# A change to a kernel

A Trainium2 kernel in Tile. Each change is traced through the code before it is run; then its result is given, and at the end why.

## The inputs

From the reference program:

~~~python
kernel_name = 'mk_macaron_d2_jaxref_r8_8c9dd1'
~~~

The reference program's inputs, by name, type and shape:

~~~text
L0_attn_x: float32 [4, 512, 128]
L0_attn_W_qkv: float32 [128, 3072]
L0_attn_RF: float32 [16, 64, 64]
L0_attn_W_out: float32 [1024, 128]
L0_attn_b_out: float32 [128]
L0_ffn_w_gate: float32 [16, 128]
L0_ffn_w1_e: float32 [16, 64, 128]
L0_ffn_w3_e: float32 [16, 64, 128]
L0_ffn_w2_e: float32 [16, 128, 64]
L0_ffn_w1_s: float32 [128, 128]
L0_ffn_w3_s: float32 [128, 128]
L0_ffn_w2_s: float32 [128, 128]
L1_attn_w_qkv: float32 [128, 3072]
L1_attn_w_o: float32 [1024, 128]
L1_attn_log_p: float32 [16, 1, 1]
L1_attn_log_a: float32 [16, 1, 1]
L1_attn_w1: float32 [32, 32]
L1_attn_b1: float32 [32]
L1_attn_w2: float32 [32, 16]
L1_attn_b2: float32 [16]
L1_ffn_Wg: float32 [128, 512]
L1_ffn_bg: float32 [512]
L1_ffn_Wu: float32 [128, 512]
L1_ffn_bu: float32 [512]
L1_ffn_Wd: float32 [512, 128]
L1_ffn_bd: float32 [128]
L1_ffn_Wq: float32 [128, 512]
L1_ffn_keys: float32 [4, 64, 2, 64]
L1_ffn_down_embed: float32 [512, 128]
L1_ffn_up_embed: float32 [512, 128]
~~~

## The kernel

This version passes the check below. Parts that the changes do not touch are left out, as marked.

~~~python
from contextlib import ExitStack
import numpy as np
import concourse.bass as bass
import concourse.tile as tile
from concourse import mybir
from concourse._compat import with_exitstack
from concourse.masks import make_identity
FP = mybir.dt.float32
AF = mybir.ActivationFunctionType
ALU = mybir.AluOpType
AX = mybir.AxisListType
PSUM = bass.MemoryType.PSUM
DRAM = bass.MemoryType.DRAM
P = 128
NB, SEQ, DIM = 4, 512, 128
NT = NB * SEQ // P
BT = SEQ // P
H, DH = 16, 64
NHP = H // 2
EPS_LN = 1e-5
NE, FE = 16, 64
NG = 4
NCH = NE * FE // P
PH, NK, TK, NX = 4, 64, 8, 512
NXC = NX // P
NEAR, NFAR = TK * NK, TK * TK
ALL = NEAR + NFAR
GQ = 8
XTOP = SEQ - GQ
RW = 640
KW = XTOP + P
GW = XTOP + 20
TW = XTOP + 72
ORDERED = {getattr(mybir.EngineType, e) for e in ("PE", "DVE", "Activation", "Pool")}
MASKED = -1.0e30
LOWEST = -3.0e38
TAKEN = -2.9e38
def bc(ap, axis, n):
    shape = list(ap.shape)
    shape.insert(axis, n)
    return ap.unsqueeze(axis).to_broadcast(shape)
# ... lines 42 to 47 stand in the diff
        nc = self.nc
        const = ctx.enter_context(tc.tile_pool(name="const", bufs=1, reuse_waits="tile"))
        self.const = const
        self.xs, self.pinned = [], False
        self.tokens()
        self.ident = const.tile([P, P], FP, tag="ident", name="ident")
        make_identity(nc, self.ident)
        self.nhalf = const.tile([P, BT], FP, tag="nhalf", name="nhalf")
        nc.vector.memset(self.nhalf, -0.5)
    def tokens(self):
        x_tok = self.t["x"].flatten_outer_dims()
        for i in range(NT):
# ... lines 60 to 63 left out
    def load(self, pool, name, shape, src, eng=None):
        w = pool.tile(shape, FP, tag=name, name=name)
        ins = (eng or self.nc.sync).dma_start(w, src)
        if self.pinned:
            self.tc.keep_in_program_order(ins)
        return w
# ... lines 70 to 74 left out
    def norm_T(self, blk, sb, ps, ps_tag, keep=None):
# ... lines 76 to 88 left out
    def norm_T_apply(self, blk, sb, ps, ps_tag, stats, keep=None, bufs=2):
        nc = self.nc
        mv, rs = stats
        pt = ps.tile([P, SEQ], FP, tag=ps_tag, name="ln_pt")
        for i in range(BT):
            if keep is None:
                xn = sb.tile([P, DIM], FP, tag="ln_xn", name="ln_xn")
            else:
                xn = keep[:, i, :DIM]
# ... lines 98 to 101 left out
        xT = sb.tile([P, SEQ], FP, tag="ln_xT", name="ln_xT", bufs=bufs)
        nc.scalar.copy(xT, pt)
        return xT
    def norm_stats(self, i, sb):
        nc = self.nc
        st = sb.tile([P, 6], FP, tag="lt_st", name="lt_st")
        mv = sb.tile([P, 2], FP, tag="lt_mv", name="lt_mv")
        nc.vector.bn_stats(st, self.xs[i])
        nc.vector.bn_aggr(mv, st)
        rs = sb.tile([P, 1], FP, tag="lt_rs", name="lt_rs")
        nc.gpsimd.tensor_scalar(rs, mv[:, 1:2], EPS_LN, None, ALU.add)
        nc.gpsimd.tensor_tensor(rs, rs, self.nhalf[:, 0:1], ALU.pow)
        return mv, rs
    def norm_apply(self, i, sb, stats):
        mv, rs = stats
# ... lines 117 to 126 stand in the diff
        nc = self.nc
        d = sd.tile([NE, SEQ], FP, tag="rows", name="rows")
        for a, rows in parts:
            nc.sync.dma_start(d[rows, :], a)
        w = sb.tile([P, NE // 2, SEQ], FP, tag="spread", name="spread")
        for o in range(2):
            at = d[o::2, :]
            at = bass.AP(at.tensor, at.offset, [[0, DH], *at.ap])
            nc.sync.dma_start(w[o * DH : (o + 1) * DH], at)
        return w
    def residual(self, i, psum, scale):
        self.nc.vector.scalar_tensor_tensor(self.xs[i], psum, scale, self.xs[i], ALU.mult, ALU.add)
# ... lines 139 to 147 left out
    def moe(self, between=None):
        nc, tc = self.nc, self.tc
        with (
            tc.tile_pool(name="m_sb", bufs=2, reuse_waits="tile") as sb,
            tc.tile_pool(name="m_d", bufs=2, space=DRAM) as sd,
            tc.tile_pool(name="m_ps", bufs=5, space=PSUM, reuse_waits="tile") as ps,
            tc.tile_pool(name="m_ps1", bufs=1, space=PSUM, reuse_waits="tile") as ps1,
            tc.tile_pool(name="m_po", bufs=2, space=PSUM, reuse_waits="tile") as pso,
        ):
            def gate(blk):
                xT = self.norm_T(blk, sb, ps, "mm")
                pl = ps1.tile([P, BT, NE], FP, tag="gate", name="pl")
# ... lines 160 to 209 left out
                ws = sb.tile([P, BT], FP, tag="ws", name="ws")
# ... lines 211 to 214 left out
                pc = ps1.tile([NE, SEQ], FP, tag="gate", name="pcT")
                for i in range(BT):
                    nc.tensor.transpose(pc[:, i * P : (i + 1) * P], w[:, i, :], self.ident)
                cT = sb.tile([NE, SEQ], FP, tag="cT", name="cT")
# ... lines 219 to 221 left out
                hT = sb.tile([P, NCH + 1, SEQ], FP, tag="hT", name="hT")
                for c in range(NCH + 1):
                    pg = ps.tile([P, SEQ], FP, tag="mm", name="pg")
                    nc.tensor.matmul(pg, self.w1[:, c * P : (c + 1) * P], xT, start=True, stop=True)
                    pu = ps.tile([P, SEQ], FP, tag="mm", name="pu")
# ... lines 227 to 235 left out
                    po = pso.tile([P, DIM], FP, tag="po", name="po")
# ... lines 237 to 261 left out
    def linear_fold(self, pool):
        nc, tc = self.nc, self.tc
        self.wf = wf = pool.tile([P, 2, H * DH], FP, tag="wf", name="wf")
# ... lines 265 to 268 left out
        with tc.tile_pool(name="af_ps", bufs=4, space=PSUM, reuse_waits="tile") as ps:
# ... lines 270 to 290 left out
    def linear_attn(self):
        nc, tc, wf = self.nc, self.tc, self.wf
        with (
            tc.tile_pool(name="a_w", bufs=1, reuse_waits="tile") as wp,
            tc.tile_pool(name="a_sb", bufs=2, reuse_waits="tile") as sb,
            tc.tile_pool(name="a_d", bufs=2, space=DRAM) as sd,
            tc.tile_pool(name="a_ps", bufs=5, space=PSUM, reuse_waits="tile") as ps,
            tc.tile_pool(name="a_po", bufs=3, space=PSUM, reuse_waits="tile") as pso,
# ... lines 299 to 305 left out
                xn = sb.tile([P, BT, DIM + 1], FP, tag="xn", name="xn")
# ... lines 307 to 315 left out
                        pk = ps.tile([P, SEQ], FP, tag="mm", name="pk")
# ... lines 317 to 325 left out
                    pq = ps.tile([P, SEQ], FP, tag="mm", name="pq")
# ... lines 327 to 334 left out
                    pu = pso.tile([P, n, DIM + 1], FP, tag="po", name="pu")
# ... lines 336 to 353 left out
                pd = pso.tile([P, SEQ], FP, tag="po", name="pd")
# ... lines 355 to 379 left out
                    pt = ps.tile([P, 4, P], FP, tag="mm", name="pt")
# ... lines 381 to 383 left out
                    pm = ps.tile([P, 4, DIM], FP, tag="mm", name="pm")
# ... lines 385 to 400 left out
                    py = pso.tile([P, DIM], FP, tag="po", name="py")
# ... lines 402 to 414 left out
    def peer_weights(self, pool, soon):
        t, nc = self.t, self.nc
        D = NX
        self.wg = self.load(pool, "wg", [P, D], t["Wg"])
        self.wu = self.load(pool, "wu", [P, D], t["Wu"])
        self.wd = self.load(pool, "wd", [P, D // P, DIM], t["Wd"].rearrange("(c p) o -> p c o", p=P))
        self.bg = self.load(pool, "bg", [P, D // P], t["bg"])
        self.bu = self.load(pool, "bu", [P, D // P], t["bu"])
        self.bd = self.load(pool, "bd", [P, DIM], t["bd"].partition_broadcast(P))
        nc.gpsimd.tensor_scalar(self.bd, self.bd, 0.5, None, ALU.mult)
        self.downT = self.load(pool, "downT", [P, NX], t["downT"])
        self.up = self.load(pool, "up", [P, NXC, DIM], t["up"].rearrange("(c p) o -> p c o", p=P))
        self.wsim = pool.tile([P, 2 * PH * NK], FP, tag="wsim", name="wsim")
        self.wqT = self.load(soon, "wqT", [P, PH, DIM], t["WqT"].rearrange("(c p) i -> p c i", p=P))
        self.kT = self.load(soon, "keysT", [P, PH, NK], t["keysT"])
    def peer_fold(self):
        nc, tc = self.nc, self.tc
        with tc.tile_pool(name="pf_ps", bufs=1, space=PSUM, reuse_waits="tile") as ps:
            for odd in range(2):
                r = slice(odd * NK, (odd + 1) * NK)
                pm = ps.tile([P, PH, NK], FP, tag=f"pm{odd}", name="pm")
                for k in range(PH):
                    nc.tensor.matmul(
                        pm[:, k, :], self.wqT[r, k, :], self.kT[r, k, :], start=True, stop=True
# ... lines 439 to 452 stand in the diff
                    u.stats = self.norm_T_stats(blk, sb)
                def norm(u):
                    u.xT = self.norm_T_apply(u.blk, sb, ps, "mm", u.stats, bufs=1)
                    u.hT = sb.tile([P, NXC, SEQ], FP, tag="hT", name="hT")
                    u.sP = sb.tile([P, NXC, SEQ], FP, tag="sP", name="sP")
                def quarter(u, c):
                    pq = ps.tile([P, 2 * PH * NK], FP, tag="mm", name="psim")
                    nc.tensor.matmul(
                        pq, u.xT[:, c * P : (c + 1) * P], self.wsim, start=True, stop=True
                    )
                    sim = sb.tile([P, 2, PH, NK], FP, tag="sim", name="sim", bufs=4)
                    nc.scalar.copy(sim.rearrange("p a h k -> p (a h k)"), pq)
                    u.sims.append(sim)
                    cols = slice(c * P, (c + 1) * P)
                    pg = ps.tile([P, SEQ], FP, tag="mm", name="pg")
                    nc.tensor.matmul(pg, self.wg[:, cols], u.xT, start=True, stop=True)
                    pd = ps.tile([P, SEQ], FP, tag="mm", name="pd")
                    nc.tensor.matmul(pd, self.downT[:, cols], u.xT, start=True, stop=True)
                    pu = ps.tile([P, SEQ], FP, tag="mm", name="pu")
                    nc.tensor.matmul(pu, self.wu[:, cols], u.xT, start=True, stop=True)
                    g = sb.tile([P, SEQ], FP, tag="g", name="g")
                    nc.scalar.activation(g, pg, AF.Silu, bias=self.bg[:, c : c + 1])
                    nc.scalar.activation(u.sP[:, c, :], pd, AF.Silu)
# ... lines 476 to 593 stand in the diff
                e.turn()
                d.select()
                f.norm(i - 2)
                d.heads()
                f.scores(i - 3, 0)
                e.weigh()
                e.finish()
                f.copies(i - 3, 0)
                f.turned(i - 2)
                b.take(0)
                f.scores(i - 3, 1)
                f.copies(i - 3, 1)
# ... lines 606 to 612 stand in the diff
                if 0 < blk < NB:
                    blocks[blk].quarter(part)
                f.scores(i - 3, 2)
                f.copies(i - 3, 2)
                nc.scalar.preload_act_table_set("natural_log_exp_and_others")
                b.norm8()
# ... lines 619 to 623 left out
                if part == 1 and 0 < blk + 1 < NB:
# ... lines 625 to 628 left out
    def attn_weights(self, pool, first):
# ... lines 630 to 637 left out
        for q in range(4):
            at = slice(q * H2, (q + 1) * H2)
# ... lines 640 to 686 left out
        self.near = keep.tile([4, H, TW], FP, tag="near", name="near")
        for q in range(4):
            nc.sync.dma_start(self.near[q], rows1[:, 3 - q : 3 - q + TW])
    def peer_and_scores(self, sd):
        nc, tc = self.nc, self.tc
        with (
            tc.tile_pool(name="q_1", bufs=1, reuse_waits="tile") as s1,
            tc.tile_pool(name="q_sb", bufs=2, reuse_waits="tile") as sb,
            tc.tile_pool(name="q_s", bufs=4, reuse_waits="tile") as ss,
            tc.tile_pool(name="q_ps2", bufs=2, space=PSUM, reuse_waits="tile") as ps2,
        ):
            kT = {}
            class Tile:
                def __init__(u, n):
                    u.n, (u.b, u.ib) = n, divmod(n, BT)
                    u.J = (u.ib + 1) * P
                    u.stats = self.norm_stats(n, sb)
                def norm(u):
                    u.xn = self.norm_apply(u.n, sb, u.stats)
                def turned(u, ps):
                    u.xT = self.norm_turn(u.xn, sb, ps)
# ... lines 708 to 718 left out
                        p = ps.tile([P, 2, 2, P], FP, tag="mm", name="p")
# ... lines 720 to 742 left out
                        pv = ps.tile([P, SEQ], FP, tag="mm", name="pv")
# ... lines 744 to 773 left out
            class Then:
                def __init__(u, ps):
                    u.ps = ps
                def stats(u, n):
                    if 0 <= n < NT:
                        self.tiles.append(Tile(n))
                def norm(u, n):
                    if 0 <= n < NT:
                        self.tiles[n].norm()
                def turned(u, n):
                    if 0 <= n < NT:
                        self.tiles[n].turned(u.ps)
                def rotate(u, n, s):
                    if 0 <= n < NT:
                        self.tiles[n].rotate(s, u.ps)
                def rotated(u, n, s):
                    if 0 <= n < NT:
                        self.tiles[n].rotated(s)
                def scores(u, n, t):
                    if 0 <= n < NT:
                        self.tiles[n].scores(t)
                def copies(u, n, t):
                    if 0 <= n < NT:
                        self.tiles[n].copies(t)
                def values_in(u, n):
# ... lines 799 to 811 stand in the diff
            tc.manual_schedule(engines=ORDERED),
        ):
            vs = {}
            class Pair:
                def __init__(u, unit, g0):
                    u.unit, u.t, u.g0, u.n = unit, unit.t, g0, (4, 2, 1, 1)[unit.t.ib]
                    g1 = g0 + 2 * u.n - 1
                    u.gs = [g1 - k for k in range(2 * u.n)]
                    u.q0 = unit.q0 + g1 * GQ
                    u.J = u.t.ib * P + u.q0 + GQ
# ... lines 822 to 830 stand in the diff
                            bass.AP(
                                x.tensor, x.offset, [[SEQ, 4 * H], [-4 * H * SEQ, m], [1, J]]
                            ),
                        )
# ... lines 835 to 841 stand in the diff
                    ):
                        kind = int(step > 0)
                        pitch = (SEQ, TW)[kind]
                        nc.sync.dma_start(
                            G[kind::2, :, :J],
                            bass.AP(x.tensor, x.offset, [[pitch, 4 * H], [step, m], [1, J]]),
                        )
                    u.G = [G.rearrange("p (n s) w -> p s n w", s=4)[:, s, :, :J] for s in range(4)]
                def load(u):
                    J, m = u.J, 2 * u.n
                    u.F = sf.tile([P, m, SEQ // u.n], FP, tag="F", name="F")
                    for half in range(2):
                        x = u.t.S[u.q0 + 4 * half : u.q0 + 4 * half + 4]
                        nc.sync.dma_start(
                            u.F[half::2, :, :J],
                            bass.AP(
                                x.tensor, x.offset, [[SEQ, 4 * H], [-GQ * H * SEQ, m], [1, J]]
                            ),
                        )
                def masks(u):
                    J = u.J
                    base = self.kz[:, u.off : u.off + J]
                    win = bass.AP(base.tensor, base.offset, [base.ap[0], [GQ, 2 * u.n], [1, J]])
                    nc.gpsimd.tensor_tensor(u.F[:, :, :J], u.F[:, :, :J], win, ALU.add)
                    if J < u.t.J:
                        nc.gpsimd.memset(u.F[:, :, J : u.t.J], 0.0)
                def mix1(u, busy):
                    J, n, u.busy = u.J, u.n, busy
                    ph = psh.tile([P, 4, n, SEQ // n], FP, tag="four", name="ph")
                    for x in range(4):
                        for r in range(4):
                            at = slice(32 * r, 32 * (r + 1))
                            nc.tensor.matmul(
                                ph[32 * x : 32 * (x + 1), r, :, :J],
                                self.w1s[at],
                                u.G[x ^ 1][at],
                                start=True,
# ... lines 879 to 885 stand in the diff
                        x = ht
                    nc.scalar.activation(ht, x, AF.Gelu, bias=self.b1)
                def mix2(u):
                    J = u.J
                    pf = [ps.tile([P, u.n, SEQ // u.n], FP, tag="one", name="pf") for _ in range(2)]
                    for r in range(4):
                        for c in range(2):
                            at = slice(c * DH, (c + 1) * DH)
                            nc.tensor.matmul(
                                pf[c][32 * r : 32 * (r + 1), :, :J],
                                self.w2b[at].rearrange("p h a -> p (h a)"),
                                u.ht[at, r, :, :J],
# ... lines 898 to 914 left out
                def exps(u):
                    mn, sm = u.unit.mn, u.unit.sm
                    for k, g in enumerate(u.gs):
                        F = u.F[:, k, : u.J]
                        nc.scalar.activation(
                            F,
                            F,
                            AF.Exp,
                            bias=mn[:, g : g + 1],
                            scale=-1.0,
                            accum_out=sm[:, g : g + 1],
                        )
                def turn(u):
                    nj, m = u.t.ib + 1, 2 * u.n
                    if not u.g0:
                        wT = s1.tile([P, BT * H * DH], FP, tag="wT", name="wT")
                        u.unit.wT = wT[:, : nj * H * u.unit.nq].rearrange(
                            "p (j h q) -> p j h q", j=nj, h=H
                        )
                    w, j1 = min(m, 4), 4 // min(m, 4)
                    for j0 in range(0, nj, j1):
                        js = range(j0, min(j0 + j1, nj))
                        for s0 in range(0, m, w):
                            pt = ps.tile([P, SEQ], FP, tag="one", name="pt")
                            for j in js:
                                for s in range(w):
                                    at = ((j - j0) * w + s) * P
                                    nc.tensor.transpose(
                                        pt[:, at : at + P],
                                        u.F[:, m - 1 - s0 - s, j * P : (j + 1) * P],
                                        self.ident,
                                    )
                            q = (u.g0 + s0) * GQ
                            nc.vector.tensor_copy(
                                u.unit.wT[:, js.start : js.stop, :, q : q + w * GQ].rearrange(
                                    "p j h (r q) -> p j h r q", q=2
                                ),
                                pt[:, : len(js) * w * P].rearrange(
                                    "p (j r h q) -> p j h r q", j=len(js), h=H, q=2
                                ),
                            )
            class Unit:
                def __init__(u, t, q0):
                    u.t, u.q0, u.nq = t, q0, P if t.ib < 2 else P // 2
                    u.ng = u.nq // GQ
# ... lines 960 to 966 stand in the diff
                    nc.vector.reciprocal(u.sm, u.sm)
                def norms(u):
                    pn = ps.tile([u.ng, P], FP, tag="one", name="pn")
                    nc.tensor.transpose(pn, u.sm, self.ident)
                    sT = sb.tile([u.ng, H, 2, 4], FP, tag="sT", name="sT")
                    nc.vector.tensor_copy(sT, pn.rearrange("g (r h q) -> g h q r", h=H, q=2))
                    d = sd.tile([H, u.nq], FP, tag="sd", name="sd")
# ... lines 974 to 976 left out
                    u.rn = sb.tile([P, NHP, u.nq], FP, tag="rn", name="rn")
                    for o in range(2):
                        at = d[o::2, :]
                        at = bass.AP(at.tensor, at.offset, [[0, DH], *at.ap])
                        nc.sync.dma_start(u.rn[o * DH : (o + 1) * DH], at)
# ... lines 982 to 988 stand in the diff
                            for j in range(nj):
                                for o in range(2):
                                    h = 2 * c + o
                                    nc.tensor.matmul(
                                        po[o * DH : (o + 1) * DH, c, :],
                                        vs[u.t.n - u.t.ib + j][:, h * DH : (h + 1) * DH],
# ... lines 995 to 998 left out
                        to, rn = [
                            v.rearrange("p c (g q r) -> p c g q r", q=2, r=4)
                            for v in (u.t.aT[:, :, u.q0 + x : u.q0 + x + nq], u.rn[:, :, x : x + nq])
                        ]
                        po = po.rearrange("p c (g r q) -> p c g q r", q=2, r=4)
                        nc.vector.tensor_tensor(to, po, rn, ALU.mult)
            def project(t):
                py = ps.tile([P, DIM], FP, tag="one", name="py")
                for c in range(NHP):
                    nc.tensor.matmul(
                        py,
                        t.aT[:, c, :],
                        self.awo[:, c, :],
                        start=(c == 0),
# ... lines 1013 to 1049 stand in the diff
                    if p is p.unit.parts[-1]:
                        n = max(k + 1, p.unit.end + 5)
# ... lines 1052 to 1073 stand in the diff
    n = Net(ctx, tc, t)
    aw = ctx.enter_context(tc.tile_pool(name="aw", bufs=1, reuse_waits="tile"))
    pw = ctx.enter_context(tc.tile_pool(name="pw", bufs=1, reuse_waits="tile"))
    nd = ctx.enter_context(tc.tile_pool(name="nd", bufs=1, space=DRAM))
    projections = ExitStack()
    qw = projections.enter_context(
        tc.tile_pool(name="qw", bufs=1, side="right", reuse_waits="tile")
    )
    with tc.tile_pool(name="mw", bufs=1, reuse_waits="tile") as mw:
        n.moe_weights(mw)
        with (
            tc.tile_pool(name="lw", bufs=1, reuse_waits="tile") as lw,
            tc.tile_pool(name="k_sb", bufs=1, reuse_waits="tile") as ks,
            tc.tile_pool(name="k_d", bufs=1, space=DRAM) as kd,
        ):
            def between(ps):
# ... lines 1090 to 1092 left out
                n.peer_weights(pw, mw)
# ... lines 1094 to 1096 left out
            n.linear_fold(mw)
        n.peer_fold()
        n.linear_attn()
        n.moe()
# ... lines 1101 to 1111 stand in the diff
    ang = np.outer(np.arange(SEQ, dtype=f), inv).astype(f).T
    return np.concatenate([np.cos(ang)] * 4), np.concatenate([np.sin(ang)] * 4)
def laid_out(i):
    def cat(*a):
# ... lines 1116 to 1118 left out
    a["w1T"] = cat(i["L0_ffn_w1_e"].reshape(NE * FE, DIM).T, i["L0_ffn_w1_s"].T)
    a["w3T"] = cat(i["L0_ffn_w3_e"].reshape(NE * FE, DIM).T, i["L0_ffn_w3_s"].T)
    a["w2T"] = np.concatenate(
        [i["L0_ffn_w2_e"].transpose(0, 2, 1).reshape(NE * FE, DIM), i["L0_ffn_w2_s"].T]
# ... lines 1123 to 1134 left out
    keys = i["L1_ffn_keys"].transpose(2, 0, 3, 1).reshape(PH, 2, NK, NK)
# ... lines 1136 to 1162 left out
~~~

## The check

Each version is built for the chip and then run in the instruction-level simulator with its race detector on. The run must end, and the outputs must be finite and agree with the reference within bounds. A version can fail by a data race, a semaphore race, a deadlock, NaN or inf, wrong values, a read of memory that it has not written, or a refusal by the build. The simulator fills memory that was never written with NaN and refuses most reads of bytes that still belong to an earlier tile. Tile gives a tile its slot at its first write; tiles of one tag take their slots in the order in which the code first writes them, while other ready work may be reordered; a deadlock over slots is found when the kernel is built.

## Change 1, to the kernel above

~~~diff
--- before.py
+++ after.py
@@ -42,6 +42,122 @@
 def rows(q):
     a = q % 4 * 2 * H + q // 4
     return slice(a, a + 2 * H - 1, 2)
+class Route:
+    def __init__(u, net, i, sb, ps, tag, spare=False):
+        u.net, u.nc, u.i, u.sb, u.ps, u.tag, u.spare = net, net.nc, i, sb, ps, tag, spare
+    def best(u):
+        nc, sb = u.nc, u.sb
+        u.top8 = sb.tile([P, 2, PH, TK], FP, tag="best", name="best")
+        for h in range(PH):
+            nc.vector.max(u.top8[:, 1, h, :], u.sim[:, 1, h, :])
+            nc.vector.max(u.top8[:, 0, h, :], u.sim[:, 0, h, TK:])
+    def near(u):
+        nc, sb = u.nc, u.sb
+        u.al = sb.tile([P, PH, NEAR + 2 * NFAR], FP, tag="al", name="al")
+        for h in range(PH):
+            nc.gpsimd.tensor_tensor(
+                u.al[:, h, :NEAR].rearrange("p (i j) -> p i j", j=NK),
+                bc(u.sim[:, 0, h, :TK], 2, NK),
+                bc(u.sim[:, 1, h], 1, TK),
+                ALU.add,
+            )
+    def far(u):
+        nc = u.nc
+        for k, x in enumerate((u.top8[:, 0], u.sim[:, 0, :, :TK])):
+            at = NEAR + k * NFAR
+            nc.gpsimd.tensor_tensor(
+                u.al[:, :, at : at + NFAR].rearrange("p h (i j) -> p h i j", j=TK),
+                bc(x, 3, TK),
+                bc(u.top8[:, 1], 2, TK),
+                ALU.add,
+            )
+    def tops(u, *heads):
+        if not heads[0]:
+            u.top = u.sb.tile([P, PH, TK], FP, tag="top", name="top")
+        for h in heads:
+            u.nc.vector.max(u.top[:, h, :], u.al[:, h, NEAR:])
+        if heads[-1] == PH - 1:
+            u.least = u.sb.tile([P, PH], FP, tag="least", name="least")
+            u.nc.vector.tensor_scalar(u.least, u.top[:, :, 0], -1.0, None, ALU.mult)
+    def replace(u, *heads):
+        if not heads[0]:
+            u.rep = u.sb.tile([P, PH, ALL], FP, tag="rep", name="rep", bufs=1 if u.spare else 2)
+        for h in heads:
+            u.nc.vector.match_replace(
+                u.rep[:, h, :], u.top[:, h, :], u.al[:, h, :ALL], LOWEST
+            )
+    def take(u, half):
+        for h in (2 * half, 2 * half + 1):
+            u.tops(h)
+            u.replace(h)
+    def norm8(u):
+        nc, sb = u.nc, u.sb
+        ex = sb.tile([P, PH, TK], FP, tag="ex", name="ex")
+        u.z = sb.tile([P, PH], FP, tag="z", name="z")
+        for h in range(PH):
+            nc.scalar.activation(
+                ex[:, h, :],
+                u.top[:, h, :],
+                AF.Exp,
+                bias=u.least[:, h : h + 1],
+                accum_out=u.z[:, h : h + 1],
+            )
+        nc.scalar.activation(u.z, u.z, AF.Ln)
+    def shift(u):
+        nc = u.nc
+        nc.vector.tensor_tensor(u.z, u.least, u.z, ALU.subtract)
+    def exps(u):
+        nc = u.nc
+        if u.spare:
+            u.wt = u.al[:, :, :ALL]
+        else:
+            u.wt = u.sb.tile([P, PH, ALL], FP, tag="wt", name="wt")
+        for h in range(PH):
+            nc.scalar.activation(
+                u.wt[:, h, :], u.al[:, h, :ALL], AF.Exp, bias=u.z[:, h : h + 1]
+            )
+    def select(u):
+        u.nc.vector.scalar_tensor_tensor(u.wt, u.rep, TAKEN, u.wt, ALU.is_lt, ALU.mult)
+    def heads(u):
+        nc, sb = u.nc, u.sb
+        nc.gpsimd.tensor_tensor(u.wt[:, 0:2], u.wt[:, 0:2], u.wt[:, 2:4], ALU.add)
+        u.ws = sb.tile([P, ALL + 1], FP, tag="ws", name="ws", bufs=1 if u.spare else 2)
+        nc.gpsimd.tensor_tensor(u.ws[:, :ALL], u.wt[:, 0], u.wt[:, 1], ALU.add)
+        x = u.net.xs[u.i]
+        nc.gpsimd.tensor_tensor(x, x, u.net.bd, ALU.add)
+    def last(u):
+        nc = u.nc
+        ws = u.ws
+        nc.vector.tensor_reduce(
+            ws[:, ALL : ALL + 1], ws[:, NEAR - 1 : ALL], AX.X, ALU.add
+        )
+        nc.vector.tensor_copy(ws[:, NEAR - 1 : NEAR], ws[:, ALL : ALL + 1])
+    def turn(u):
+        nc, ps = u.nc, u.ps
+        u.pw = ps.tile([P, NXC, P], FP, tag=u.tag, name="pw")
+        for c in range(NXC):
+            nc.tensor.transpose(u.pw[:, c, :], u.ws[:, c * P : (c + 1) * P], u.net.ident)
+        u.po = ps.tile([P, DIM], FP, tag=u.tag, name="po")
+        for c in range(NXC):
+            nc.tensor.matmul(
+                u.po,
+                u.hT[:, c, :],
+                u.net.wd[:, c, :],
+                start=(c == 0),
+                stop=False,
+            )
+    def weigh(u):
+        nc, sb = u.nc, u.sb
+        u.cT = sb.tile([P, NXC, P], FP, tag="cT", name="cT", bufs=1 if u.spare else 2)
+        nc.vector.tensor_tensor(u.cT, u.pw, u.sP, ALU.mult)
+    def finish(u):
+        nc = u.nc
+        for c in range(NXC):
+            nc.tensor.matmul(
+                u.po, u.cT[:, c, :], u.net.up[:, c, :], start=False, stop=(c == NXC - 1)
+            )
+    def add(u):
+        u.net.residual(u.i, u.po, 0.5)
 class Net:
     def __init__(self, ctx, tc, t):
         self.tc, self.nc, self.t = tc, tc.nc, t
@@ -117,10 +233,10 @@
         xn = sb.tile([P, DIM], FP, tag="lt_xn", name="lt_xn")
         self.nc.vector.tensor_scalar(xn, self.xs[i], mv[:, 0:1], rs, ALU.subtract, ALU.mult)
         return xn
-    def norm_turn(self, xn, sb, ps):
-        pt = ps.tile([P, P], FP, tag="mm", name="lt_pt")
+    def norm_turn(self, xn, sb, ps, tag="mm", bufs=2):
+        pt = ps.tile([P, P], FP, tag=tag, name="lt_pt")
         self.nc.tensor.transpose(pt, xn, self.ident)
-        xT = sb.tile([P, P], FP, tag="lt_xT", name="lt_xT")
+        xT = sb.tile([P, P], FP, tag="lt_xT", name="lt_xT", bufs=bufs)
         self.nc.scalar.copy(xT, pt)
         return xT
     def spread(self, sb, sd, parts):
@@ -439,14 +555,14 @@
                     )
                 dst = self.wsim.rearrange("p (k o n) -> p k o n", o=2, n=NK)
                 nc.vector.tensor_copy(dst[:, :, odd, :], pm)
-    def peer(self, then=None):
+    def peer(self, then):
         nc, tc = self.nc, self.tc
         with (
             tc.tile_pool(name="p_sb", bufs=2, reuse_waits="tile") as sb,
-            tc.tile_pool(name="p_ps", bufs=4 if then else 8, space=PSUM, reuse_waits="tile") as ps,
+            tc.tile_pool(name="p_ps", bufs=4, space=PSUM, reuse_waits="tile") as ps,
             tc.manual_schedule(engines=ORDERED),
         ):
-            blocks, state = {}, {}
+            blocks = {}
             class Block:
                 def __init__(u, blk):
                     u.blk, u.sims = blk, []
@@ -476,118 +592,22 @@
                     nc.vector.scalar_tensor_tensor(
                         u.hT[:, c, :], pu, self.bu[:, c : c + 1], g, ALU.add, ALU.mult
                     )
-            class Route:
-                def __init__(u, i):
-                    u.i, (u.blk, u.k) = i, divmod(i, BT)
-                    u.sim = blocks[u.blk].sims[u.k]
-                def best(u):
-                    u.top8 = sb.tile([P, 2, PH, TK], FP, tag="best", name="best")
-                    for h in range(PH):
-                        nc.vector.max(u.top8[:, 1, h, :], u.sim[:, 1, h, :])
-                        nc.vector.max(u.top8[:, 0, h, :], u.sim[:, 0, h, TK:])
-                def sums(u):
-                    u.al = sb.tile([P, PH, NEAR + 2 * NFAR], FP, tag="al", name="al")
-                    for h in range(PH):
-                        nc.gpsimd.tensor_tensor(
-                            u.al[:, h, :NEAR].rearrange("p (i j) -> p i j", j=NK),
-                            bc(u.sim[:, 0, h, :TK], 2, NK),
-                            bc(u.sim[:, 1, h], 1, TK),
-                            ALU.add,
-                        )
-                    for k, x in enumerate((u.top8[:, 0], u.sim[:, 0, :, :TK])):
-                        at = NEAR + k * NFAR
-                        nc.gpsimd.tensor_tensor(
-                            u.al[:, :, at : at + NFAR].rearrange("p h (i j) -> p h i j", j=TK),
-                            bc(x, 3, TK),
-                            bc(u.top8[:, 1], 2, TK),
-                            ALU.add,
-                        )
-                def take(u, half):
-                    if not half:
-                        u.top = sb.tile([P, PH, TK], FP, tag="top", name="top")
-                        u.rep = sb.tile([P, PH, ALL], FP, tag="rep", name="rep")
-                    for h in (2 * half, 2 * half + 1):
-                        nc.vector.max(u.top[:, h, :], u.al[:, h, NEAR:])
-                        nc.vector.match_replace(
-                            u.rep[:, h, :], u.top[:, h, :], u.al[:, h, :ALL], LOWEST
-                        )
-                    if half:
-                        u.least = sb.tile([P, PH], FP, tag="least", name="least")
-                        nc.vector.tensor_scalar(u.least, u.top[:, :, 0], -1.0, None, ALU.mult)
-                def norm8(u):
-                    ex = sb.tile([P, PH, TK], FP, tag="ex", name="ex")
-                    u.z = sb.tile([P, PH], FP, tag="z", name="z")
-                    for h in range(PH):
-                        nc.scalar.activation(
-                            ex[:, h, :],
-                            u.top[:, h, :],
-                            AF.Exp,
-                            bias=u.least[:, h : h + 1],
-                            accum_out=u.z[:, h : h + 1],
-                        )
-                    nc.scalar.activation(u.z, u.z, AF.Ln)
-                def shift(u):
-                    nc.vector.tensor_tensor(u.z, u.least, u.z, ALU.subtract)
-                def exps(u):
-                    u.wt = sb.tile([P, PH, ALL], FP, tag="wt", name="wt")
-                    for h in range(PH):
-                        nc.scalar.activation(
-                            u.wt[:, h, :], u.al[:, h, :ALL], AF.Exp, bias=u.z[:, h : h + 1]
-                        )
-                def select(u):
-                    wf = u.wt.rearrange("p h k -> p (h k)")
-                    nc.vector.scalar_tensor_tensor(
-                        wf, u.rep.rearrange("p h k -> p (h k)"), TAKEN, wf, ALU.is_lt, ALU.mult
-                    )
-                def heads(u):
-                    nc.gpsimd.tensor_tensor(u.wt[:, 0:2], u.wt[:, 0:2], u.wt[:, 2:4], ALU.add)
-                    u.ws = sb.tile([P, ALL + 1], FP, tag="ws", name="ws")
-                    nc.gpsimd.tensor_tensor(u.ws[:, :ALL], u.wt[:, 0], u.wt[:, 1], ALU.add)
-                    x = self.xs[u.i]
-                    nc.gpsimd.tensor_tensor(x, x, self.bd, ALU.add)
-                def last(u):
-                    ws = u.ws
-                    nc.vector.tensor_reduce(
-                        ws[:, ALL : ALL + 1], ws[:, NEAR - 1 : ALL], AX.X, ALU.add
-                    )
-                    nc.vector.tensor_copy(ws[:, NEAR - 1 : NEAR], ws[:, ALL : ALL + 1])
-                def turn(u):
-                    u.pw = ps.tile([P, NXC, P], FP, tag="mm", name="pw")
-                    for c in range(NXC):
-                        nc.tensor.transpose(u.pw[:, c, :], u.ws[:, c * P : (c + 1) * P], self.ident)
-                    hT = blocks[u.blk].hT
-                    u.po = ps.tile([P, DIM], FP, tag="mm", name="po")
-                    for c in range(NXC):
-                        nc.tensor.matmul(
-                            u.po,
-                            hT[:, c, u.k * P : (u.k + 1) * P],
-                            self.wd[:, c, :],
-                            start=(c == 0),
-                            stop=False,
-                        )
-                def weigh(u):
-                    u.cT = sb.tile([P, NXC, P], FP, tag="cT", name="cT")
-                    sP = blocks[u.blk].sP
-                    nc.vector.tensor_tensor(u.cT, u.pw, sP[:, :, u.k * P : (u.k + 1) * P], ALU.mult)
-                def finish(u):
-                    for c in range(NXC):
-                        nc.tensor.matmul(
-                            u.po, u.cT[:, c, :], self.up[:, c, :], start=False, stop=(c == NXC - 1)
-                        )
-                def add(u):
-                    self.residual(u.i, u.po, 0.5)
             blocks[0] = Block(0)
             blocks[0].norm()
             for c in range(BT):
                 blocks[0].quarter(c)
-            more = then(ps) if then else None
+            f = then(ps)
             tiles = {}
             no = type("No", (), {"__getattr__": lambda u, name: lambda *a: None})()
-            for i in range(-3, NT + (3 if then else 1)):
+            for i in range(-3, NT + 3):
                 if i + 3 < NT:
-                    tiles[i + 3] = Route(i + 3)
+                    blk, k = divmod(i + 3, BT)
+                    u = tiles[i + 3] = Route(self, i + 3, sb, ps, "mm")
+                    u.sim = blocks[blk].sims[k]
+                    u.hT, u.sP = [
+                        x[:, :, k * P : (k + 1) * P] for x in (blocks[blk].hT, blocks[blk].sP)
+                    ]
                 a, b, c, d, e = [tiles.get(i + k, no) for k in (3, 2, 1, 0, -1)]
-                f = more or no
                 blk, part = divmod(i + 4, BT)
                 c.shift()
                 c.exps()
@@ -606,7 +626,8 @@
                 a.best()
                 e.add()
                 f.stats(i - 1)
-                a.sums()
+                a.near()
+                a.far()
                 b.take(1)
                 f.rotate(i - 2, 1)
                 f.rotated(i - 2, 1)
@@ -799,13 +820,13 @@
                     if 0 <= n < NT:
                         self.tiles[n].values_in(u.ps)
             self.peer(Then)
-    def attn(self):
+    def attn(self, out):
         nc, tc = self.nc, self.tc
         with (
             tc.tile_pool(name="t_1", bufs=1, reuse_waits="tile") as s1,
             tc.tile_pool(name="t_sb", bufs=2, reuse_waits="tile") as sb,
             tc.tile_pool(name="t_f", bufs=10, reuse_waits="tile") as sf,
-            tc.tile_pool(name="t_g", bufs=3, reuse_waits="tile") as sg,
+            tc.tile_pool(name="t_e", bufs=2, reuse_waits="tile") as se,
             tc.tile_pool(name="t_d", bufs=4, space=DRAM) as sd,
             tc.tile_pool(name="t_ph", bufs=1, space=PSUM, reuse_waits="tile") as psh,
             tc.tile_pool(name="t_ps", bufs=4, space=PSUM, reuse_waits="tile") as ps,
@@ -822,9 +843,16 @@
                     u.off = XTOP - u.t.ib * P - u.q0
                 def load_hidden(u):
                     J, m = u.J, 4 * u.n
+                    w = rows4.pop(0)
+                    rows4.append(w)
                     if u.n == 1:
-                        w = fixed.pop(0)
-                        fixed.append(w)
+                        if w not in fixed:
+                            fixed.append(w)
+                            x = self.near
+                            nc.sync.dma_start(
+                                w[1::2],
+                                bass.AP(x.tensor, x.offset, [[TW, 4 * H], [0, m], [1, GW]]),
+                            )
                         x, to = u.t.S[u.q0 + 4 : u.q0 + 8], w[0::2, 0, u.off : u.off + J]
                         nc.sync.dma_start(
                             bass.AP(to.tensor, to.offset, [to.ap[0], [GW + 4, m], [1, J]]),
@@ -835,7 +863,10 @@
                         ats = [u.off + 4 * s for s in range(m)]
                         u.G = [w[:, s : s + 1, a : a + J] for s, a in enumerate(ats)]
                         return
-                    G = sg.tile([P, m, SEQ // u.n], FP, tag="G", name="G")
+                    if w in fixed:
+                        fixed.remove(w)
+                    G = w.rearrange("p m j -> p (m j)")[:, : 4 * SEQ]
+                    G = G.rearrange("p (m j) -> p m j", m=m)
                     for x, at, step in (
                         (u.t.S[u.q0 + 4 : u.q0 + 8], 0, -4 * H * SEQ),
                         (self.near[:, :, u.off :], u.off, 4),
@@ -879,7 +910,7 @@
                                 stop=True,
                                 tile_position=(32 * r, 32 * x),
                             )
-                    u.ht = sb.tile([P, 4, n, SEQ // n], FP, tag="ht", name="ht", bufs=3)
+                    u.ht = sb.tile([P, 4, n, SEQ // n], FP, tag="ht", name="ht")
                     x, ht = ph[:, :, :, :J], u.ht[:, :, :, :J]
                     if busy:
                         nc.vector.tensor_copy(ht, x)
@@ -960,7 +991,7 @@
                     u.mn = sb.tile([P, u.ng], FP, tag="mn", name="mn", bufs=3)
                     u.parts = [Pair(u, g) for g in range(0, u.ng, (8, 4, 2, 2)[t.ib])]
                 def softmax(u):
-                    u.sm = sb.tile([P, u.ng], FP, tag="sm", name="sm")
+                    u.sm = sb.tile([P, u.ng], FP, tag="sm", name="sm", bufs=2)
                     for p in u.parts:
                         p.exps()
                 def invert(u):
@@ -982,7 +1013,7 @@
                 def values(u):
                     nj, nq = u.t.ib + 1, P // 2
                     if not u.q0:
-                        u.t.aT = sb.tile([P, NHP, P], FP, tag="aT", name="aT")
+                        u.t.aT = s1.tile([P, NHP, P], FP, tag="aT", name="aT")
                     for x in range(0, u.nq, nq):
                         po = ps.tile([P, NHP, nq], FP, tag="one", name="po")
                         for c in range(NHP):
@@ -1013,37 +1044,90 @@
                         stop=(c == NHP - 1),
                     )
                 self.residual(t.n, py, 1.0)
-            fixed = [s1.tile([P, 4, GW], FP, tag=f"fixed{k}", name="fixed") for k in range(3)]
-            def fix(w):
-                x = self.near
-                for k in range(4):
-                    nc.sync.dma_start(
-                        w[1::2, k, :], bass.AP(x.tensor, x.offset, [[TW, 4 * H], [1, GW]])
-                    )
+            rows4 = [s1.tile([P, 4, GW], FP, tag=f"rows4_{k}", name="rows4") for k in range(3)]
+            fixed = []
+            class Experts(Route):
+                def __init__(u, i):
+                    Route.__init__(u, self, i, se, ps, "one", True)
+                    u.stats = self.norm_stats(i, se)
+                def norm(u):
+                    u.xn = self.norm_apply(u.i, se, u.stats)
+                def turned(u):
+                    u.xT = self.norm_turn(u.xn, se, ps, "one", 4)
+                def keys(u):
+                    pq = ps.tile([P, 2 * PH * NK], FP, tag="one", name="psim")
+                    nc.tensor.matmul(pq, u.xT, self.wsim, start=True, stop=True)
+                    u.sim = se.tile([P, 2, PH, NK], FP, tag="sim", name="sim", bufs=1)
+                    nc.scalar.copy(u.sim.rearrange("p a h k -> p (a h k)"), pq)
+                def dense(u):
+                    u.pd = pd = psh.tile([P, 4, NXC, P], FP, tag="four", name="pd")
+                    for k, w in enumerate((self.downT, self.wg, self.wu)):
+                        for c in range(NXC):
+                            nc.tensor.matmul(
+                                pd[:, k, c, :],
+                                w[:, c * P : (c + 1) * P],
+                                u.xT,
+                                start=True,
+                                stop=True,
+                            )
+                    u.sP = se.tile([P, NXC, P], FP, tag="sP", name="sP", bufs=1)
+                    u.hT = se.tile([P, NXC, P], FP, tag="hT", name="hT", bufs=1)
+                    nc.scalar.activation(u.sP, pd[:, 0], AF.Silu)
+                    for c in range(NXC):
+                        nc.scalar.activation(
+                            u.hT[:, c, :], pd[:, 1, c, :], AF.Silu, bias=self.bg[:, c : c + 1]
+                        )
+                def gate(u):
+                    for c in range(NXC):
+                        nc.vector.scalar_tensor_tensor(
+                            u.hT[:, c, :],
+                            u.pd[:, 2, c, :],
+                            self.bu[:, c : c + 1],
+                            u.hT[:, c, :],
+                            ALU.add,
+                            ALU.mult,
+                        )
+                def store(u):
+                    nc.sync.dma_start(out[u.i * P : (u.i + 1) * P, :], self.xs[u.i])
+                    stored.append(u.i)
             units = [Unit(t, q) for t in self.tiles for q in range(0, P, P if t.ib < 2 else P // 2)]
             pairs = [p for u in units for p in u.parts]
-            todo, late = {}, {}
+            todo, middle, late, stored = {}, {}, {}, []
             def at(k, f, *a):
                 todo.setdefault(k, []).append((f, a))
-            lead, lag = 2, 2
-            turns, busy = [], False
-            for k in range(-lead, len(pairs) + lag + 12):
-                n = k + lead
-                if 0 <= k < len(fixed):
-                    fix(fixed[k])
+            waiting, mixed, turns = list(pairs), {}, []
+            ready, routed, last_u = [], None, None
+            dense, busy, k = -1, False, 0
+            def load(n):
                 if n < len(pairs):
-                    p = pairs[n]
-                    p.load_hidden()
-                    p.load()
-                    if p is p.unit.parts[0] and not p.unit.q0:
-                        v = s1.tile([P, H * DH], FP, tag=f"v{p.t.ib}", name="v", bufs=2)
-                        nc.sync.dma_start(v, p.t.v)
-                        vs[p.t.n] = v
-                second = pairs[k - lag] if 0 <= k - lag < len(pairs) else None
+                    pairs[n].load_hidden()
+                    pairs[n].load()
+            def values_of(t):
+                v = s1.tile([P, H * DH], FP, tag="v", name="v", bufs=6)
+                nc.sync.dma_start(v, t.v)
+                vs[t.n] = v
+            def finished(t):
+                u = Experts(t.n)
+                at(k + 1, u.norm)
+                end(k + 1, u.turned)
+                end(k + 2, ready.append, u)
+            def end(k, f, *a):
+                late.setdefault(k, []).append((f, a))
+            def run(todo):
+                for f, a in todo.pop(k, ()):
+                    f(*a)
+            load(0)
+            load(1)
+            waiting[0].masks()
+            while len(stored) < NT:
+                if waiting and dense != k:
+                    load(len(pairs) - len(waiting) + 2)
+                second = mixed.pop(k - 2, None)
+                if second and second is second.unit.parts[0] and not second.unit.q0:
+                    values_of(second.t)
                 if second and not second.busy:
                     second.mix2()
-                for f, a in todo.pop(k, ()):
-                    f(*a)
+                run(todo)
                 if turns and turns[0][1] <= k:
                     p = turns.pop(0)[0]
                     p.turn()
@@ -1052,22 +1136,60 @@
                         at(n, p.unit.values)
                         if p.unit.q0 + p.unit.nq == P:
                             at(n + 1, project, p.t)
+                            end(n + 1, finished, p.t)
+                run(middle)
                 if second and second.busy:
                     second.mix2()
-                if 0 <= k < len(pairs):
-                    pairs[k].mix1(busy)
-                if 0 <= k + 1 < len(pairs):
-                    pairs[k + 1].masks()
-                for f, a in late.pop(k, ()):
-                    f(*a)
-                busy = second is not None and second is second.unit.parts[-1]
-                if busy:
-                    full = second.unit
+                if dense == k:
+                    last_u.dense()
+                elif waiting:
+                    p = waiting.pop(0)
+                    p.mix1(busy)
+                    mixed[k], busy = p, False
+                    if waiting:
+                        waiting[0].masks()
+                run(late)
+                full = second.unit if second and second is second.unit.parts[-1] else None
+                experts = fresh = None
+                if routed and k >= routed.soonest and (full or not waiting and not mixed):
+                    experts, routed = routed, None
+                busy = busy or full is not None or experts is not None
+                if not routed and ready:
+                    routed = fresh = ready.pop(0)
+                    fresh.soonest = k + 4
+                    fresh.keys()
+                if experts:
+                    nc.scalar.preload_act_table_set("natural_log_exp_and_others")
+                    experts.norm8()
+                if full:
                     full.softmax()
                     full.end = k
-                    late[k + 2] = [(full.invert, ())]
+                    end(k + 2, full.invert)
                     at(k + 3, full.norms)
                     turns.extend((p, k + 2) for p in full.parts)
+                if experts:
+                    u = last_u = experts
+                    dense = k + 3
+                    middle.setdefault(k + 1, []).extend(
+                        [(u.replace, (2, 3)), (u.shift, ()), (u.exps, ())]
+                    )
+                    middle[k + 4] = [(u.gate, ())]
+                    end(k + 4, u.select)
+                    end(k + 4, u.heads)
+                    end(k + 6, u.last)
+                    middle.setdefault(k + 7, []).extend(
+                        (g, ()) for g in (u.turn, u.weigh, u.finish)
+                    )
+                    end(k + 7, u.add)
+                    at(k + 11, u.store)
+                if fresh:
+                    u = fresh
+                    end(k + 1, u.near)
+                    at(k + 2, u.best)
+                    end(k + 2, u.far)
+                    end(k + 3, u.tops, 0, 1, 2, 3)
+                    end(k + 4, u.replace, 0, 1)
+                k += 1
 @with_exitstack
 def net(ctx: ExitStack, tc: tile.TileContext, t: dict, out: bass.AP):
     nc = tc.nc
@@ -1101,11 +1223,7 @@
     with tc.tile_pool(name="sd", bufs=NT, space=DRAM) as sd:
         n.peer_and_scores(sd)
         projections.close()
-        n.attn()
-    n.peer()
-    out_tok = out.flatten_outer_dims()
-    for i in range(NT):
-        (nc.sync if i % 2 else nc.scalar).dma_start(out_tok[i * P : (i + 1) * P, :], n.xs[i])
+        n.attn(out.flatten_outer_dims())
 def rope_tables():
     f = np.float32
     inv = f(1.0) / np.power(f(10000.0), np.arange(0, DH, 2, dtype=f) / f(DH))
~~~

### Trace

**Step 1. Hunks, in order.**
- New class `Route`: tiles `best`, `al`, `top`, `least`, `rep`, `ex`, `z`, `wt`, `ws`, `cT`; PSUM `pw`, `po` under `u.tag`; `spare` sets bufs 1 and aliases `wt` onto `al`.
- `norm_turn`: new `tag` and `bufs`, defaults as before.
- `peer`: `then` is required, PSUM bufs 4, old `Route` removed, `u.sim/hT/sP` bound at creation, `sums` split into `near` and `far`.
- `attn(self, out)`: pool `t_g` becomes `t_e`.
- `load_hidden`: three `rows4` tiles serve both layouts; `fixed` lists those holding constant odd rows.
- `ht` bufs 3 to 2; `sm` bufs 2; `aT` to pool `t_1`, bufs 1; `v` one tag, bufs 6.
- New `Experts`, dictionaries `todo/middle/late`, new main loop, output stores inside it.
- `net`: final `peer()` and output loop removed.

**Step 2. `Route` in `peer`.** `u.hT` is now read at creation. Can it be missing? `u.sim = blocks[blk].sims[k]` already needs `quarter(k)`, and `norm` sets `hT` and `sP` before any quarter. For route 4, made at i=1, the quarter came at i=0 (`divmod(4, 4)` gives block 1, part 0). `take(0)` runs tops(0), replace(0), tops(1), replace(1); `take(1)` ends with h=3, so `least` is written before `norm8`. `select` now takes three-dimensional views with the same elements.

**Step 3. `rows4`.** Pair j uses tile j%3. The prologue loads 0 and 1; step k loads two past the next `mix1`, and a dense step neither loads nor pops. Pair 3 reuses tile 0 after `mix1` of pair 0 is written down. Flat view: 4·524 = 2096 ≥ 2048, split as m=16 by 128 or m=8 by 256.

For n=1, `off+J = 504+8 = 512`; with s=3 the window ends at 524 = GW. Odd rows are filled by `[[TW, 4 * H], [0, m], [1, GW]]`, 64×4×524, within TW=576. The zero step is on the source, which the Trainium skill's DMA page allows. Could a later n=1 pair find stale odd rows? `fixed.remove(w)` runs when a wide pair takes the tile, and each batch has 2+4=6 wide pairs, so all three tiles are refilled. Even rows are rewritten for every pair.

**Step 4. Single and double slots of the pair path.** `ht`: `mix1` at k is read by `mix2` at k+2, and both places of `mix2` precede `mix1` at k+2. Two slots suffice.

`F`, ten slots: a first part mixed at s is turned at s+7; loads reach index +9, ten tiles, and the next load comes a step later. A dense step delays loads and never the turns, so the count does not rise.

`aT`, one slot: a four-part unit ending at E turns at E+2..E+5, values E+6, project E+7. The following two-part unit ends E+2, turns E+6 and E+7, values E+8. In general each unit's turn and end are later, so its values come at least one step after; in an equal step the project was appended first.

`v`, six slots: four of the batch remain until values at E+6. New ones come at E+1 and E+3 and then E+7, so at most six.

**Step 5. One expert at K.** `fresh` at k0: keys k0, near late k0+1, best k0+2, far late k0+2, tops late k0+3, replace(0,1) late k0+4. `soonest` is k0+4 and the check follows `run(late)`, so `norm8` has `top` and `least`.

Then middle K+1: replace(2,3), shift, exps. With `spare`, exps overwrites `al`; is `al` still needed? Both replaces have already read it. Dense K+3, gate middle K+4, select and heads late K+4, last late K+6, turn/weigh/finish middle K+7, add late K+7, store K+11.

**Step 6. The closest following expert, K+4.** Its `fresh` was at K, so replace(0,1) is also late K+4; the experts block appends select and heads before the fresh block appends replace. The single `rep` is read first.
- `sim`: next keys at least four steps later; last reader is far at +2.
- `hT`, `sP`: next dense at K+7 follows middle K+7, which reads them.
- `ws`: next heads at K+8, after turn at K+7.
- `al`: a third one is written no earlier than K+5, after heads at K+4.

`middle[k + 4] = ...` assigns rather than appends. An entry there would need an expert at K-3 or K, and spacing is at least four, so nothing is lost. `dense` and `last_u` are replaced no earlier than K+4, after K+3.

**Step 7. `lt_xT`, four slots: can projections outrun experts?** A fifth copy would wait on a dense that stands later in PE order, a deadlock. Let a batch end at E. The previous tile 3 turns into `xT` at E+8, tile 0 at E+10, tile 1 at about E+15, tile 2 at about E+24.

Tile 2 of the previous batch is taken at E+7 and is dense at E+10. Tile 3 is taken at E+16 (dense E+19), tile 0 at E+20 (dense E+23), tile 1 at the next end, E+26 (dense +3). At E+15 tiles 3, 0 and 1 are alive: three. At E+24 only tiles 1 and 2. The first batch takes tile 0 at 15 and tile 1 at 19. After the last pair, `not waiting and not mixed` admits one every four steps. Four slots are enough.

**Step 8. PSUM.** `four` is 4·4·128·4 = 8 KiB, four banks, as `ph`; `one` has four: eight in all. `pd` is read by ACT in dense and by gate in middle K+4, before `mix1` at K+4. Each matmul in `dense` is its own group, so clearing a bank's bits costs nothing.

At K+7 `pw`, `po` and two `pf` are at most four; `po` is freed by add in that step. `po` stays open from turn to finish in its own bank, so no foreign first matmul clears its bits. `gate` has one PSUM tensor input; GpSimd steps touch SBUF only.

**Step 9. Space.** The total cannot be formed, but the growth can. Freed: G 24576, ht 8192, aT 4096, v 8192 = 45056 bytes. Added: al 20480, rep 9216, ws about 2336, cT/sP/hT/sim 8192, lt_xT 2048, lt_xn 1024, best 512, top 256, ex 256, small ones about 320 = 44640. The result is not larger.

**Step 10. Ending and names.** `k` inside `finished` is the loop's current value. Additions inside `run` go to later steps. Every tile reaches `project`, `finished` and `store`, so 16 stores end the loop. `xs[i]` is read by norm before heads adds `bd`, and add precedes the store; Tile orders these. Membership `w in fixed` relies on identity of tile objects, whose class is not printed.

**Step 11. Weighing.** No fault was found. The riskiest access is the single `rep` slot beside the in-place `al`, closed by `end(k + 4, u.select)` standing before `end(k + 4, u.replace, 0, 1)`. What remains is the `xT` count and unprinted lines. The forecast is a pass.

Verdict before the run: it passes the check (chance of passing: 84 in 100).

### Result

The version passed the check. It also gave the right result on a Trainium2 chip.

## Why change 1 passed

A near version deadlocked:

~~~text
DeadlockException: Deadlock detected!
Tile ph_8085 (needed by I-8086, InstMatmult from kernel.py::905) is waiting for a slot of tag 'four' of pool 't_ph' (bufs=1); all of that tag's slots are held by pd_8017.
Tile F_8301 (needed by I-8302, InstDMACopy from kernel.py::886) is waiting for a slot of tag 'F' (without tag= or offset=, a tile's tag is its name) of pool 't_f' (bufs=10); all of that tag's slots are held by F_7465, F_7530, F_7582, F_7682, F_7738, F_7803, F_7860, F_8055, F_8127, F_8172.
[cut]
~~~

From that version to this one (the hunks that bear on the fault; 3 others are left out):

~~~diff
--- before.py
+++ after.py
@@ -1166,25 +1170,24 @@
                 if experts:
                     u = last_u = experts
-                    last, dense = k, k + 3
-                    middle[k + 1] = [(u.shift, ()), (u.exps, ())]
-                    at(k + 4, u.select)
-                    end(k + 5, u.gate)
+                    dense = k + 3
+                    middle.setdefault(k + 1, []).extend(
+                        [(u.replace, (2, 3)), (u.shift, ()), (u.exps, ())]
+                    )
+                    middle[k + 4] = [(u.gate, ())]
+                    end(k + 4, u.select)
                     end(k + 4, u.heads)
                     end(k + 6, u.last)
-                    at(k + 7, u.turn)
-                    at(k + 7, u.weigh)
-                    end(k + 7, u.finish)
-                    at(k + 8, u.add)
+                    middle.setdefault(k + 7, []).extend(
+                        (g, ()) for g in (u.turn, u.weigh, u.finish)
+                    )
+                    end(k + 7, u.add)
                     at(k + 11, u.store)
-                if not routed and ready and k >= last:
-                    u = routed = ready.pop(0)
-                    at(k + 1, u.keys)
+                if fresh:
+                    u = fresh
+                    end(k + 1, u.near)
                     at(k + 2, u.best)
-                    end(k + 2, u.near)
-                    end(k + 3, u.far)
+                    end(k + 2, u.far)
                     end(k + 3, u.tops, 0, 1, 2, 3)
                     end(k + 4, u.replace, 0, 1)
-                    end(k + 5, u.replace, 2, 3)
-                    u.soonest = k + 5
                 k += 1
 @with_exitstack
~~~

The weakest place is `psh`, whose tag `four` has one slot shared by `pd` and every `ph`. `dense` takes it at K+3 (K is the step at which an expert starts); `mix1` asks for it again at K+4. `gate` is the last reader of `pd`. The line `middle[k + 4] = [(u.gate, ())]` places it in `run(middle)`, ahead of `p.mix1(busy)` in that step, so VectorE can free the slot without any later PE work.

The near version wrote `end(k + 5, u.gate)`, after the `mix1` calls of K+4 and K+5. Its message says this: `ph_8085`, needed by the InstMatmult I-8086, waits for `four`, held by `pd_8017`. The matmul stalls the ordered PE queue. The printed part of the message does not name the other half. Likely it is the turn at K+5, whose transposes follow that `mix1` on PE and whose `nc.vector.tensor_copy` stands before `gate` on VectorE. The waiting `F_8301`, with ten slots held, is likely a consequence, since `F` is released through those turns.

The deciding rule, from the code and the message: under the fixed engine order (`manual_schedule(engines=ORDERED)`), a single slot's last reader must not stand behind work that waits for its next holder.

The trace in hindsight. Step 8 decided it: `pd` is read "by gate in middle K+4, before `mix1` at K+4", the exact order the near version broke. Step 11 named `rep` as riskiest instead; that order also holds.

Step 7 is false at "tile 1 at 19". Tile 1 of the first batch ends at 7, is projected at 14, turned at 15 and ready at 16, so `soonest` is 20. The end at 19 is too early; `dense` at 18 moves the next end to 24, where it is taken. Four `lt_xT` slots still suffice.

Step 4 is false at "never the turns": a dense step between the parts of a unit moves its end, and so its turns, one step later, as `dense` at 27 does. The loads move by the same step, so ten `F` slots still hold. Its third new `v` comes at E+8, not E+7, because the expert taken at E makes E+3 a dense step; six slots still suffice.

The pass settles for build and simulator the slot counts of steps 4 and 7, the space of step 9, and that the membership test of step 10 leaves no stale odd rows.

To carry over. When a new user joins a one-slot PSUM tag under a fixed engine order, check that its last reader is written before the next holder's first write, or at least not behind work on its own engine that needs that write's queue to advance.
